# A change to a kernel

A Trainium2 kernel in raw Bass. Each change is traced through the code before it is run; then its result is given, and at the end why.

## The inputs

From the reference program:

~~~python
kernel_name = 'mk_vit_tower_d1_tok_img768_r4_c83518'
~~~

The reference program's inputs, by name, type and shape:

~~~text
x: float32 [64, 3, 224, 224]
L0_tok_W: float32 [192, 768]
L0_tok_b: float32 [192]
L0_attn_wq: float32 [192, 192]
L0_attn_bq: float32 [192]
L0_attn_wk: float32 [192, 192]
L0_attn_bk: float32 [192]
L0_attn_wv: float32 [192, 192]
L0_attn_bv: float32 [192]
L0_attn_wo: float32 [192, 192]
L0_attn_bo: float32 [192]
L0_ffn_Wg: float32 [192, 4]
L0_ffn_bg: float32 [4]
L0_ffn_W1: float32 [4, 192, 768]
L0_ffn_b1: float32 [4, 768]
L0_ffn_W2: float32 [4, 768, 192]
L0_ffn_b2: float32 [4, 192]
~~~

## The kernel

This version passes the check below. Parts that the changes do not touch are left out, as marked.

~~~python
from contextlib import ExitStack
import concourse.bass as bass
import numpy as np
from concourse import mybir
from concourse.alu_op_type import AluOpType as ALU
F32 = mybir.dt.float32
BF16 = mybir.dt.bfloat16
I32 = mybir.dt.int32
U32 = mybir.dt.uint32
ACT = mybir.ActivationFunctionType
AX = mybir.AxisListType
B, CH, IMG, PATCH = 64, 3, 224, 16
E, NH, HD = 192, 12, 16
NE, HID = 4, 768
SIDE = IMG // PATCH
TOK = SIDE * SIDE
NTOK = B * TOK
# ... lines 18 to 20 left out
GT = GI * TOK
# ... lines 22 to 24 left out
KC = E // 2
PJ = PD // 128
HG = KC // HD
HALF = GT // 2
CAP = 98 * 128
FT = 128
NFT = 102
LIST = NE * CAP + 4 * FT
FILLS = 12
ROW = E + 2
# ... lines 35 to 37 left out
NSPLIT = len(Q_PARTS)
SK = NSPLIT * HD
assert NTOK <= CAP and NTOK // FT + NE - 1 <= NFT and LIST % (128 * FILLS) == 0 and SK + 2 <= 128
# ... lines 41 to 80 left out
def body_jobs(kind):
    if kind == "prologue":
# ... lines 83 to 95 left out
KINDS = ["prologue", "first", "mid", "last", "tail"]
# ... lines 97 to 108 left out
def uses_before(kind, g, b):
    c = {k: TABLES[k][1][b] for k in KINDS}
    if kind == "prologue":
        return 0
    if kind == "first":
        return c["prologue"]
    if kind == "mid":
        return (g - 1) * c["mid"] + (c["prologue"] + c["first"])
    n = c["prologue"] + c["first"] + (NG - 2) * c["mid"]
    return n if kind == "last" else n + c["last"]
def wait(eng, sem, value):
    if not (isinstance(value, int) and value <= 0):
        eng.wait_ge(sem, value)
class Body:
    def __init__(self, kind, g, parity, earlier=None, earlier_prev=None):
        self.kind, self.g, self.parity = kind, g, parity
        self.earlier = g // 2 if earlier is None else earlier
        self.earlier_prev = (g - 1) // 2 if earlier is None else earlier_prev
        self.next = g + 1 if kind != "prologue" else 0
        self.next_par = 1 - parity if kind != "prologue" else 0
        self.steps = {"prologue": 0, "tail": 0}.get(kind, GI)
    def bank(self, i, job, arg):
        table = TABLES[self.kind][0]
        b, n = table[(i, job, arg)] if (i, job, arg) in table else table[(i - 1, job, arg)]
        return b, uses_before(self.kind, self.g, b) + n
    def jobs(self, i, slot):
        return [(j, a) for s, j, a in body_jobs(self.kind)[i] if s == slot]
    def finished(self, i, tile_of):
        prev = (tile_of == "wo" and i == 0) or (tile_of == "D" and i <= 1) or tile_of == "route"
        if self.kind == "tail":
            return NG - 1, (NG - 1) % 2, (NG - 1) // 2
        return (self.g - 1, 1 - self.parity, self.earlier_prev) if prev else (self.g, self.parity, self.earlier)
def all_bodies(eng, run):
    run(Body("prologue", 0, 0))
    run(Body("first", 0, 0))
    with eng.Fori(0, (NG - 2) // 2) as pair:
        run(Body("mid", pair * 2 + 1, 1, pair, pair))
        run(Body("mid", pair * 2 + 2, 0, pair + 1, pair))
    run(Body("last", NG - 1, 1))
    run(Body("tail", NG, 0))
def build(nc, xT, wtok, wqk, wv, wo, w1, b1, w2, btok, bqk, bv, bo, wg, bg, b2, rope_cos, rope_sin,
          ident_in, tri_in, ones_in, scan_mask, desc_in, base_in, tokid_in, tvec_in, out):
    rows_d = nc.dram_tensor("token_rows", (NTOK + 1, ROW), F32, kind="Internal").ap()
    parts_d = [nc.dram_tensor(f"parts{f}", (3, 2 * E, HALF), BF16, kind="Internal").ap() for f in range(2)]
    list_d = nc.dram_tensor("expert_lists", (LIST, 1), I32, kind="Internal").ap()
    with ExitStack() as whole:
        def sem(name):
            return whole.enter_context(nc.semaphore(name))
        def sb_in(ctx, name, shape, dt=F32):
            return ctx.enter_context(nc.sbuf_tensor(name, shape, dt))
        def sb(name, shape, dt=F32):
            return sb_in(whole, name, shape, dt)
        w1_sb = sb("w1_sb", [KC + 1, NE, 2, HID])
        w2_sb = sb("w2_sb", [128, NE, PJ, E])
        ident = sb("ident", [128, 128])
        identb = sb("identb", [128, 128], BF16)
        places = sb("places", [TP, NE])
        base_sb = sb("base_sb", [TP, NE])
        tvec = sb("tvec", [1, NFT])
        tile_expert = sb("tile_expert", [1, NFT], I32)
        tile_place = sb("tile_place", [1, NFT], I32)
        wtok_loaded = sem("wtok_loaded")
        loaded = sem("loaded")
        loaded2 = sem("loaded2")
        rows_stored = [sem(f"rows_stored{p}") for p in range(2)]
        filled = sem("filled")
        listed = [sem(f"listed{p}") for p in range(2)]
        consts_set = sem("consts_set")
        waits_passed = sem("waits_passed")
        def settle(eng):
            eng.sem_inc(waits_passed, 1)
        with ExitStack() as ctx:
            def s1(name, shape, dt=F32):
                return sb_in(ctx, name, shape, dt)
            wtok_sb = s1("wtok_sb", [128, PJ, E])
            wqk_sb = s1("wqk_sb", [KC + 1, 2, 2 * E])
            wv_sb = s1("wv_sb", [KC + 1, 2, E])
            wo_sb = s1("wo_sb", [KC + 1, 2, E])
            btok_sb = s1("btok_sb", [TP, E])
            wg_sb = s1("wg_sb", [TP, NE, E])
            bg_sb = s1("bg_sb", [TP, NE])
            cos_sb = s1("cos_sb", [TP, NT, 2, 4])
            sin_sb = s1("sin_sb", [TP, NT, 2, 4])
            tri = s1("tri", [TP, TP])
            ones = s1("ones", [TP, TP])
            mask_sb = s1("mask_sb", [TP, NE * NT])
            desc_sb = s1("desc_sb", [TP, NE])
            tok_now = s1("tok_now", [TP, 2, NT], I32)
            half_neg = s1("half_neg", [TP, 2])
            sentinels = s1("sentinels", [128, LIST // 128 // FILLS], I32)
            nowhere = s1("nowhere", [TP, 1], I32)
            zero_row = s1("zero_row", [1, ROW])
            x_sb = s1("x_sb", [128, NT, PJ, TP])
            h = s1("h", [TP, 2, NT, E])
            stats = s1("stats", [TP, 2, 6])
            mv = s1("mv", [TP, 2, 2])
            rstd = s1("rstd", [TP, 2, 1])
            hn = s1("hn", [TP, 2, E])
            hnT = s1("hnT", [KC + 1, 2, GT])
            qk = s1("qk", [TP, 2, 2 * E])
            rot = s1("rot", [TP, 2 * NH, 2, 4])
            qkT = s1("qkT", [KC, 4, TP])
            parts = [s1(f"part{n}", [KC, 4, GT], BF16) for n in range(3)]
            qst = s1("qst", [SK + 2, NH, GT], BF16)
            kst = s1("kst", [SK + 2, NH, GT], BF16)
            v_sb = s1("v_sb", [QC, 2, 2 * GI, NH, HD + 1])
            nmax = s1("nmax", [QC, 2, NH])
            nrest = s1("nrest", [QC, 2, NH])
            nparts = s1("nparts", [QC, 2, 2 * NH], BF16)
            nT = s1("nT", [2 * NH, TOK], BF16)
            prob = s1("prob", [QC, 4, 2, TOK])
            oT = s1("oT", [128, 3, TOK])
            rden = s1("rden", [QC, 2, NH])
            on = s1("on", [QC, 2, E])
            onT = s1("onT", [KC + 1, 2, GT])
            h2 = s1("h2", [TP, 2, NT, ROW])
            stats2 = s1("stats2", [TP, 2, 6])
            hn2 = s1("hn2", [TP, E])
            junk = s1("junk", [TP, NE, E])
            logit = s1("logit", [TP, NE, NT])
            top = s1("top", [TP, NT])
            pick = s1("pick", [TP, NE, NT])
            hot = s1("hot", [TP, NE, NT])
            seen = s1("seen", [TP, NE, NT])
            start = s1("start", [TP, NE])
            place = s1("place", [TP, NE, NT])
            place1 = s1("place1", [TP, NT])
            place_i = s1("place_i", [TP, 2, NT], I32)
            s_bank = [ctx.enter_context(nc.psum_tensor(f"s_bank{n}", [128, 512], F32)) for n in range(2)]
            st_bank = [ctx.enter_context(nc.psum_tensor(f"st_bank{n}", [128, 512], F32)) for n in range(2)]
            o_bank = ctx.enter_context(nc.psum_tensor("o_bank", [128, 512], F32))
            work = [ctx.enter_context(nc.psum_tensor(f"work{n}", [128, 512], F32)) for n in range(WORK_BANKS)]
            work_written = [sem(f"work_written{n}") for n in range(WORK_BANKS)]
            work_read = [sem(f"work_read{n}") for n in range(WORK_BANKS)]
            x_in = [sem(f"x_in{t}") for t in range(NT)]
            stats_made = sem("stats_made")
            mv_made = sem("mv_made")
            eps_added = sem("eps_added")
            rstd_made = sem("rstd_made")
            hn_made = sem("hn_made")
            rope_step = sem("rope_step")
            roped = sem("roped")
            split_step = sem("split_step")
            split_made = sem("split_made")
            parts_out = [sem(f"parts_out{f}") for f in range(2)]
            stacked = [sem(f"stacked{f}") for f in range(2)]
            s_written = sem("s_written")
            max_made = sem("max_made")
            nmax_step = sem("nmax_step")
            nparts_made = sem("nparts_made")
            shifted = sem("shifted")
            st_written = sem("st_written")
            exp_made = sem("exp_made")
            pv_written = sem("pv_written")
            o_read = sem("o_read")
            rden_made = sem("rden_made")
            h2_made = sem("h2_made")
            stats2_made = sem("stats2_made")
            mv2_made = sem("mv2_made")
            eps2_added = sem("eps2_added")
            rstd2_made = sem("rstd2_made")
            hn2_made = sem("hn2_made")
            logit_made = sem("logit_made")
            route_step = sem("route_step")
            seen_made = sem("seen_made")
            placed = sem("placed")
            o_cleared = sem("o_cleared")
            STACK_INC = 16 * 2 * NSPLIT
            HOT_STEPS, ROUTE_STEPS = 6, 11
            block = ctx.enter_context(nc.Block())
            @block.sync
            def _(sp):
                def load_x(group, t):
                    if isinstance(group, int):
                        src = xT[group * NT + t]
                    else:
                        src = xT.rearrange("(g t) p n -> g t p n", t=NT)[bass.ds(group, 1), t, :, :].rearrange(
                            "g p n -> (g p) n")
                    sp.dma_start(x_sb[:, t, :, :].rearrange("p j n -> p (j n)"), src).then_inc(x_in[t], 16)
                for t in range(2):
                    load_x(0, t)
                sp.dma_start(wtok_sb[:], wtok).then_inc(wtok_loaded, 16)
                consts = [(btok_sb, btok), (ident, ident_in), (wqk_sb[0:KC], wqk), (wqk_sb[KC:KC + 1, 1, :], bqk),
                          (cos_sb, rope_cos), (sin_sb, rope_sin), (wv_sb[0:KC], wv), (wv_sb[KC:KC + 1, 1, :], bv),
                          (wo_sb[0:KC], wo), (wo_sb[KC:KC + 1, 1, :], bo), (wg_sb, wg), (bg_sb, bg), (tri, tri_in), (ones, ones_in),
                          (mask_sb, scan_mask), (desc_sb, desc_in), (base_sb, base_in), (places, base_in),
                          (tok_now[:, 1, :], tokid_in), (tvec, tvec_in)]
                for dst, src in consts:
                    d = dst if isinstance(dst, bass.AP) else dst[tuple([slice(None)] * len(dst.shape))]
                    sp.dma_start(d, src).then_inc(loaded, 16)
# ... lines 299 to 313 stand in the diff
                    wait(sp, st_written, (group * GI + 2 * f - 2) * NH)
                    settle(sp)
                    cols = slice(f * HALF, (f + 1) * HALF)
                    wait(sp, stacked[f], group * STACK_INC)
                    for which in range(3):
                        sp.dma_start(parts_d[f][which].rearrange("(c p) t -> p c t", c=4),
                                     parts[which][:, :, cols]).then_inc(parts_out[f], 16)
                    sp.wait_ge(parts_out[f], (group + 1) * 48)
                    for n in range(NSPLIT):
                        for dst, a, which in ((qst, 0, Q_PARTS[n]), (kst, E, K_PARTS[n])):
                            sp.dma_start(dst[n * HD:(n + 1) * HD, :, cols],
                                         parts_d[f][which, a:a + E].rearrange("(h d) t -> d h t", d=HD)
                                         ).then_inc(stacked[f], 16)
                def shift(i, step):
                    b, n = step
                    sp.wait_ge(work_read[b], n + 1)
                    for s in range(2):
                        sp.dma_start(qst[SK + s:SK + s + 1, :, i * TOK:(i + 1) * TOK],
                                     nT[s * NH:(s + 1) * NH, :]
                                     ).then_inc(shifted, 16)
                def run(bd):
                    g = bd.g
                    if bd.kind == "prologue":
                        for t in range(NT):
# ... lines 338 to 343 stand in the diff
                        return
                    for i in range(GI):
                        if i == 0:
                            stack(g, 1)
                        if i == 2 and bd.kind != "last":
                            stack(g + 1, 0)
                        if i == 2 and bd.kind != "first":
                            store_rows(g - 1, 1 - bd.parity)
                        for t in A_TILES[i]:
                            if bd.kind == "last":
                                break
                            if isinstance(g, int) and g + 2 >= NG:
                                break
                            load_next(bd, i, t)
                        if not (bd.kind == "last" and i == 3):
                            shift((i + 1) % GI, bd.bank(i, "trM", 0))
                def load_next(bd, i, t):
                    b, n = bd.bank(i, "patchA", t)
                    sp.wait_ge(work_read[b], n + 1)
                    load_x(bd.next + 1, t)
                def store_rows(group, par):
                    sp.wait_ge(rstd2_made, group * NT + NT)
                    dst = (rows_d[0:NTOK].rearrange("(g t p) c -> g p t c", t=NT, p=TP)[group]
                           if isinstance(group, int) else
                           rows_d[0:NTOK].rearrange("(g t p) c -> g p t c", t=NT, p=TP)[bass.ds(group, 1)]
                           .rearrange("g p t c -> (g p) t c"))
                    sp.dma_start(dst, h2[:, par, :, :]).then_inc(rows_stored[par], 16)
                run(Body("prologue", 0, 0))
                run(Body("first", 0, 0))
                with sp.Fori(0, (NG - 2) // 2 - 1) as pair:
                    run(Body("mid", pair * 2 + 1, 1, pair, pair))
                    run(Body("mid", pair * 2 + 2, 0, pair + 1, pair))
                run(Body("mid", NG - 3, 1))
                run(Body("mid", NG - 2, 0))
                run(Body("last", NG - 1, 1))
                run(Body("tail", NG, 0))
                sp.wait_ge(rows_stored[0], 16 * (NG // 2 + 1))
                sp.wait_ge(rows_stored[1], 16 * (NG // 2 + 1))
                sp.wait_ge(loaded2, 48)
            @block.tensor
            def _(pe):
                def wait_read(bd, i, job, arg):
                    b, n = bd.bank(i, job, arg)
                    pe.wait_ge(work_read[b], n + 1)
                def begin(bd, i, job, arg):
                    b, n = bd.bank(i, job, arg)
                    wait(pe, work_read[b], n)
                    return work[b], work_written[b]
                def patchA(bd, i, t):
                    bank, written = begin(bd, i, "patchA", t)
                    pe.wait_ge(x_in[t], (bd.next + 1) * 16)
                    for j in range(PJ // 2):
                        pe.matmul(bank[0:TP, 0:E], x_sb[:, t, j, :], wtok_sb[:, j, :], start=(j == 0), stop=False)
                def patchB(bd, i, t):
                    b, _ = bd.bank(i, "patchA", t)
                    bank, written = work[b], work_written[b]
                    for j in range(PJ // 2, PJ):
                        mm = pe.matmul(bank[0:TP, 0:E], x_sb[:, t, j, :], wtok_sb[:, j, :],
                                       start=(j == 0), stop=(j == PJ - 1))
                    mm.then_inc(written, 1)
                def trH(bd, i, t):
                    T = bd.next * NT + t
                    if bd.kind == "prologue" and t == 0:
                        pe.wait_ge(loaded, 16 * N_CONSTS)
                        pe.wait_ge(consts_set, 9)
                        pe.wait_ge(o_cleared, 1)
                    bank, written = begin(bd, i, "trH", t)
                    pe.wait_ge(hn_made, T + 1)
                    tp = (bd.next_par + t) % 2
                    for c in range(2):
                        mm = pe.transpose(bank[0:KC, c * TP:(c + 1) * TP], hn[:, tp, c * KC:(c + 1) * KC],
                                          ident[0:TP, 0:TP])
                    mm.then_inc(written, 1)
                def qk_product(bd, i, t):
                    bank, written = begin(bd, i, "qk", t)
                    wait_read(bd, i, "trH", t)
                    for c in range(2):
                        mm = pe.matmul(bank[0:TP, 0:2 * E], hnT[0:KC + c, c, t * TP:(t + 1) * TP],
                                       wqk_sb[0:KC + c, c, :],
                                       start=(c == 0), stop=(c == 1))
                    mm.then_inc(written, 1)
                def trQ(bd, i, t):
                    T = bd.next * NT + t
                    bank, written = begin(bd, i, "trQ", t)
                    pe.wait_ge(roped, T + 1)
                    tp = (bd.next_par + t) % 2
                    for c in range(4):
                        mm = pe.transpose(bank[0:KC, c * TP:(c + 1) * TP], qk[:, tp, c * KC:(c + 1) * KC],
                                          ident[0:TP, 0:TP])
                    mm.then_inc(written, 1)
                def v_product(bd, i, m):
                    bank, written = begin(bd, i, "V", m)
                    wait_read(bd, i, "trH", NT - 1)
                    for k in range(2):
                        for c in range(2):
                            a = (2 * m + k) * QC
                            mm = pe.matmul(bank[0:QC, k * E:(k + 1) * E], hnT[0:KC + c, c, a:a + QC],
                                           wv_sb[0:KC + c, c, :],
                                           start=(c == 0), stop=(c == 1))
                    mm.then_inc(written, 1)
                def trO(bd, i, c, image):
                    bank, written = begin(bd, i, "trO", c)
                    pe.wait_ge(o_read, (image + 1) * 3)
                    for q in range(3):
                        mm = pe.transpose(bank[0:QC, q * 128:(q + 1) * 128], oT[:, q, c * QC:(c + 1) * QC],
                                          ident[:, :])
                    mm.then_inc(written, 1)
                def trN(bd, i, image):
                    bank, written = begin(bd, i, "trN", 0)
                    wait_read(bd, i, "trO", 1)
                    for c in range(2):
                        for k in range(2):
                            mm = pe.transpose(bank[0:KC, c * TOK + k * QC:c * TOK + (k + 1) * QC],
                                              on[:, k, c * KC:(c + 1) * KC], ident[0:QC, 0:QC])
                    mm.then_inc(written, 1)
                def wo_product(bd, i, tiles, image):
                    bank, written = begin(bd, i, "wo", tiles)
                    wait_read(bd, i, "trN", 0)
                    for n, t in enumerate(tiles):
                        for c in range(2):
                            mm = pe.matmul(bank[0:TP, n * E:(n + 1) * E], onT[0:KC + c, c, t * TP:(t + 1) * TP],
                                           wo_sb[0:KC + c, c, :], start=(c == 0), stop=(c == 1))
                    mm.then_inc(written, 1)
                def trM(bd, i, image):
                    bank, written = begin(bd, i, "trM", 0)
                    pe.wait_ge(nparts_made, image + 1)
                    narrow = bank[:, :].bitcast(BF16)
                    for k in range(2):
                        mm = pe.transpose(narrow[0:2 * NH, k * QC:(k + 1) * QC],
                                          nparts[:, k, :], identb[0:QC, 0:QC])
                    mm.then_inc(written, 1)
                def route(bd, i, group):
                    bank, written = begin(bd, i, "route", 0)
                    pe.wait_ge(seen_made, group + 1)
# ... lines 478 to 480 left out
                def scores(image, i, hd):
# ... lines 482 to 488 left out
                    for k in range(2):
                        mm = pe.matmul(s_bank[hd % 2][0:QC, k * TOK:(k + 1) * TOK],
                                       qst[0:SK, hd, a + k * QC:a + (k + 1) * QC], kst[0:SK, hd, a:a + TOK],
# ... lines 492 to 496 left out
                def scores_T(image, i, hd):
# ... lines 498 to 502 left out
                    for k in range(2):
                        mm = pe.matmul(st_bank[hd % 2][0:QC, k * TOK:(k + 1) * TOK],
                                       kst[:, hd, a + k * QC:a + (k + 1) * QC], qst[:, hd, a:a + TOK],
# ... lines 506 to 542 left out
                def run(bd):
                    groups_at[0] = bd.g
                    if bd.kind == "prologue":
# ... lines 546 to 572 left out
            def _(act):
                def copy(out_, in_):
                    return act.activation(out_, in_, ACT.Copy)
                def do_jobs(bd, i, slot, image):
                    for job, arg in bd.jobs(i, slot):
# ... lines 578 to 582 left out
                        if job == "trH":
                            ins = copy(hnT[0:KC, :, arg * TP:(arg + 1) * TP],
                                       bank[0:KC, 0:2 * TP].rearrange("p (c t) -> p c t", c=2))
# ... lines 586 to 593 left out
                        elif job == "trQ":
# ... lines 595 to 599 left out
                            view = bank[0:KC, 0:4 * TP].rearrange("p (c t) -> p c t", c=4)
                            copy(qkT[:, :, :], view)
                            copy(parts[0][:, :, arg * TP:(arg + 1) * TP], view).then_inc(read, 1)
                        elif job == "trN":
                            a = ((i - 1) % GI) * TOK
                            copy(onT[0:KC, :, a:a + TOK],
                                 bank[0:KC, 0:2 * TOK].rearrange("p (c t) -> p c t", c=2)).then_inc(read, 1)
# ... lines 607 to 615 left out
                def run(bd):
                    if bd.kind == "prologue":
# ... lines 618 to 645 left out
            def _(dve):
# ... lines 647 to 675 left out
                def residual(bd, i, tiles):
                    group, par, earlier = bd.finished(i, "wo")
                    bank, read, n = reader(bd, i, "wo", tiles)
                    dve.wait_ge(rows_stored[par], 16 * (earlier + 1))
# ... lines 680 to 721 left out
                def places_of(bd, i):
                    group, par, earlier = bd.finished(i, "route")
                    n = [HOT_STEPS]
                    def step(ins):
                        n[0] += 1
                        chain(ins, route_step, group * ROUTE_STEPS + n[0])
                    bank, read, m = reader(bd, i, "route", 0)
                    step(dve.tensor_tensor(start[:, :], bank[0:TP, 0:NE], places[:, :], ALU.add))
                    dve.tensor_tensor(places[:, :], bank[0:TP, NE:2 * NE], places[:, :], ALU.add).then_inc(read, 1)
                    dve.wait_ge(read, m + 1)
                    step(dve.tensor_tensor(place[:, :, :], seen[:, :, :], over_tiles(start[:, :]), ALU.add))
                    step(dve.tensor_tensor(place[:, :, :], place[:, :, :], hot[:, :, :], ALU.mult))
                    step(dve.tensor_reduce(place1[:, :], place[:, :, :].rearrange("p e t -> p t e"), AX.X, ALU.add))
                    dve.wait_ge(listed[par], earlier * (16 * NT) + 16)
                    step(dve.tensor_scalar(tok_now[:, par, :], tok_now[:, 1 - par, :], float(GT), None, ALU.add))
                    dve.tensor_copy(place_i[:, par, :], place1[:, :]).then_inc(placed, 1)
                    assert n[0] == ROUTE_STEPS
                def row_max(image, hd):
                    H = image * NH + hd
                    dve.wait_ge(s_written, H + 1)
                    if hd == 0:
                        wait(dve, nparts_made, image)
                    dve.tensor_reduce(nmax[:, :, hd], s_bank[hd % 2][0:QC, 0:2 * TOK].rearrange(
                        "p (k t) -> p k t", k=2), AX.X, ALU.max, negate=True).then_inc(max_made, 1)
                def split_max(image):
                    dve.wait_ge(max_made, (image + 1) * NH)
                    wait(dve, shifted, image * 32)
                    chain(dve.tensor_copy(nparts[:, :, 0:NH], nmax[:, :, :]), nmax_step, 2 * image + 1)
                    chain(dve.tensor_tensor(nrest[:, :, :], nmax[:, :, :], nparts[:, :, 0:NH], ALU.subtract),
                          nmax_step, 2 * image + 2)
                    dve.tensor_copy(nparts[:, :, NH:2 * NH], nrest[:, :, :]).then_inc(nparts_made, 1)
                def do_jobs(bd, i, slot, image):
                    for job, arg in bd.jobs(i, slot):
                        if job == "stats":
                            patch(bd, i, arg)
                        elif job == "norm":
                            norm(bd, arg)
                        elif job == "divide":
                            divide(bd, i, arg, image - 1)
                        elif job == "add":
                            residual(bd, i, arg)
                        elif job == "D":
                            logits(bd, i, arg)
                        elif job == "hot":
                            hot_experts(bd, i)
                        elif job == "place":
                            places_of(bd, i)
                        elif job == "negmax":
                            split_max(image + 1)
                def run(bd):
                    if bd.kind == "prologue":
                        do_jobs(bd, 0, 0, 0)
                        for hd in range(NH):
                            row_max(0, hd)
                        do_jobs(bd, 1, 0, -1)
                        return
                    if bd.kind == "tail":
                        for i in range(len(body_jobs(bd.kind))):
                            for slot in range(NH):
                                do_jobs(bd, i, slot, B)
                        return
                    for i in range(GI):
                        image = bd.g * GI + i
                        for slot in range(NH):
                            if not (bd.kind == "last" and i == GI - 1):
                                for hd in S_HEADS[slot]:
# ... lines 788 to 794 stand in the diff
                dve.wait_ge(loaded, 16 * N_CONSTS)
                dve.tensor_copy(identb[:, :], ident[:, :]).then_inc(consts_set, 1)
                all_bodies(dve, run)
            @block.gpsimd
            def _(pool):
                def power(dst, variance, s_eps, s_done, T, n):
                    settle(pool)
                    pool.tensor_scalar(dst, variance, EPS, None, ALU.add).then_inc(s_eps, n)
                    pool.wait_ge(s_eps, T + 1)
                    pool.tensor_tensor(dst, dst, half_neg[:, 0:n], ALU.pow).then_inc(s_done, n)
                def patch(bd, t):
                    T = bd.next * NT + t
                    tp = (bd.next_par + t) % 2
                    pool.wait_ge(mv_made, T + 1)
                    wait(pool, hn_made, T - 1)
                    power(rstd[:, tp, :], mv[:, tp, 1:2], eps_added, rstd_made, T, 1)
                def rope(bd, i, t):
                    T = bd.next * NT + t
                    b, n = bd.bank(i, "qk", t)
                    pool.wait_ge(work_read[b], n + 1)
                    view = qk[:, (bd.next_par + t) % 2, :].rearrange("p (h a d) -> p h a d", a=2, d=HD // 2)
                    first = view[:, :, :, 0:4]
                    def table(x):
                        return x[:, t, :, :].unsqueeze(1).to_broadcast([TP, 2 * NH, 2, 4])
                    wait(pool, roped, T)
                    pool.tensor_tensor(rot[:, :, :, :], first, table(sin_sb), ALU.mult).then_inc(rope_step, 1)
                    pool.wait_ge(rope_step, 3 * T + 1)
                    pool.tensor_tensor(first, first, table(cos_sb), ALU.mult).then_inc(rope_step, 1)
                    pool.wait_ge(rope_step, 3 * T + 2)
                    pool.tensor_tensor(first[:, :, 0, :], first[:, :, 0, :], rot[:, :, 1, :],
                                       ALU.add).then_inc(rope_step, 1)
                    pool.wait_ge(rope_step, 3 * T + 3)
                    pool.tensor_tensor(first[:, :, 1, :], first[:, :, 1, :], rot[:, :, 0, :],
                                       ALU.add).then_inc(roped, 1)
                def split(bd, i, t):
                    T = bd.next * NT + t
                    cols = slice(t * TP, (t + 1) * TP)
                    b, n = bd.bank(i, "trQ", t)
                    pool.wait_ge(work_read[b], n + 1)
                    pool.tensor_tensor(parts[1][:, :, cols], qkT[:, :, :], parts[0][:, :, cols], ALU.subtract)
                    pool.tensor_tensor(qkT[:, :, :], qkT[:, :, :], parts[0][:, :, cols],
                                       ALU.subtract).then_inc(split_step, 1)
                    pool.wait_ge(split_step, T + 1)
                    pool.tensor_tensor(parts[2][:, :, cols], qkT[:, :, :], parts[1][:, :, cols],
                                       ALU.subtract).then_inc(split_made, 1)
                def statistics2(bd, i, tiles):
                    group, par, _ = bd.finished(i, "wo")
                    T = group * NT + tiles[-1]
                    var = h2[:, par, tiles[0]:tiles[-1] + 1, E + 1]
                    pool.wait_ge(mv2_made, T + 1)
                    power(var, var, eps2_added, rstd2_made, T, len(tiles))
                def list_tokens(bd, i):
                    group, par, _ = bd.finished(i, "route")
                    pool.wait_ge(placed, group + 1)
                    settle(pool)
                    for t in range(NT):
                        pool.indirect_dma_start(
                            out=list_d, out_offset=bass.IndirectOffsetOnAxis(
                                ap=place_i[:, par, t:t + 1].bitcast(U32), axis=0),
                            in_=tok_now[:, par, t:t + 1], in_offset=None, bounds_check=LIST - 1,
                            oob_is_err=False).then_inc(listed[par], 16)
                def do_jobs(bd, i, slot):
                    for job, arg in bd.jobs(i, slot):
                        if job == "stats":
                            patch(bd, arg)
                        elif job == "qk":
                            rope(bd, i, arg)
                        elif job == "trQ":
                            split(bd, i, arg)
                        elif job == "add":
# ... lines 865 to 887 stand in the diff
        def s2(name, shape, dt=F32):
            return sb(name, shape, dt)
        count_i = s2("count_i", [1, 3, NE], I32)
        tiles_of = s2("tiles_of", [1, NE])
        tiles_f = s2("tiles_f", [1, 2, NE])
        past = s2("past", [1, 3, NFT])
        te = s2("te", [1, 3, NFT])
        idx = s2("idx", [128, NFT], I32)
        row_idx = s2("row_idx", [128, 2], I32)
        out_idx = s2("out_idx", [128, 2], I32)
        b2_sb = s2("b2_sb", [128, NE * E])
        got = s2("got", [128, 2, ROW])
        xn = s2("xn", [128, 2, E])
        hb = s2("hb", [128, 4, E])
        xnT = s2("xnT", [KC + 1, 2, 2, FT])
        act_h = s2("act_h", [128, 2, HID])
        hT = s2("hT", [128, PJ, FT])
        y = s2("y", [128, 2, E])
        h_bank = [whole.enter_context(nc.psum_tensor(f"h_bank{n}", [128, 2, 512], F32)) for n in range(2)]
        x_bank = whole.enter_context(nc.psum_tensor("x_bank", [128, 512], F32))
        t_bank = [whole.enter_context(nc.psum_tensor(f"t_bank{n}", [128, 512], F32)) for n in range(2)]
        y_bank = whole.enter_context(nc.psum_tensor("y_bank", [128, 512], F32))
        table_step = sem("table_step")
        table_made = sem("table_made")
        ones_set = sem("ones_set")
        b2_loaded = sem("b2_loaded")
        idx_in = [sem(f"idx_in{n}") for n in range(4)]
        row_idx_made = sem("row_idx_made")
        out_idx_made = sem("out_idx_made")
        gathered = [sem(f"gathered{p}") for p in range(2)]
        xn_made = sem("xn_made")
        hb_made = sem("hb_made")
        xT_written = sem("xT_written")
        xT_read = sem("xT_read")
        h_written = sem("h_written")
        gelu_made = sem("gelu_made")
        hT_written = sem("hT_written")
        hT_read = sem("hT_read")
        y_written = sem("y_written")
        y_made = sem("y_made")
        scattered = [sem(f"scattered{p}") for p in range(2)]
        def all_tiles(eng, run):
            for t in (0, 1):
                run(t, t, 0)
            with eng.Fori(0, (NFT - 6) // 4) as m:
                for j in range(2, 6):
                    run(m * 4 + j, j % 4, m + j // 4)
            for t in range(NFT - 4, NFT):
                run(t, t % 4, t // 4)
        def has_next(t, ahead=1):
            return not (isinstance(t, int) and t + ahead >= NFT)
        def has_former(t):
            return not (isinstance(t, int) and t == 0)
        def column(a, t):
            return a[:, t:t + 1] if isinstance(t, int) else a[:, bass.ds(t, 1)]
        def at(table, t):
            return table[0:1, t:t + 1] if isinstance(t, int) else table[0:1, bass.ds(t, 1)]
        block = whole.enter_context(nc.Block())
        @block.sync
        def _(sp):
            sp.dma_start(b2_sb[:], b2).then_inc(b2_loaded, 16)
            sp.wait_ge(table_made, 1)
            def run(t, slot, q):
                if not (isinstance(t, int) and t < 4):
                    sp.wait_ge(idx_in[slot], q * 16)
                place = sp.value_load(at(tile_place, t), min_val=0, max_val=LIST - FT)
                sp.dma_start(column(idx, t), list_d[bass.ds(place, FT), :]).then_inc(idx_in[slot], 16)
            for t in range(4):
                run(t, t, 0)
            with sp.Fori(1, NFT // 4) as m:
# ... lines 958 to 962 left out
        def _(pool):
            def gather(t, slot, q):
# ... lines 965 to 974 left out
                pool.indirect_dma_start(out=got[:, par, :], out_offset=None, in_=rows_d,
                                        in_offset=bass.IndirectOffsetOnAxis(
                                            ap=row_idx[:, par:par + 1].bitcast(U32), axis=0),
                                        bounds_check=NTOK, oob_is_err=False).then_inc(gathered[par], 16)
            def scatter(t, slot, k):
# ... lines 980 to 987 left out
                pool.indirect_dma_start(out=out,
                                        out_offset=bass.IndirectOffsetOnAxis(
                                            ap=out_idx[:, par:par + 1].bitcast(U32), axis=0),
                                        in_=y[:, par, :], in_offset=None, bounds_check=NTOK - 1,
                                        oob_is_err=False).then_inc(scattered[par], 16)
# ... lines 993 to 1004 left out
        def _(pe):
# ... lines 1006 to 1009 left out
            def tr_x(t, par):
                pe.wait_ge(xn_made, t + 1)
                wait(pe, xT_read, t)
                for c in range(2):
                    mm = pe.transpose(x_bank[0:KC, c * FT:(c + 1) * FT], xn[:, par, c * KC:(c + 1) * KC],
                                      ident[:, :])
                mm.then_inc(xT_written, 1)
            def up(t, par, e):
                pe.wait_ge(xT_read, t + 1)
                wait(pe, gelu_made, t - 1)
                for f in range(2):
                    for c in range(2):
                        rows = KC + c
                        mm = pe.matmul(h_bank[par][:, f, 0:HID // 2], xnT[0:rows, par, c, :],
                                       w1_sb[0:rows, bass.ds(e, 1), c, f * (HID // 2):(f + 1) * (HID // 2)]
# ... lines 1025 to 1034 left out
            def down(t, e):
                wait(pe, y_made, t)
                for j in range(PJ):
                    if j % 3 == 0:
                        pe.wait_ge(hT_read, 2 * t + 1 + j // 3)
                    mm = pe.matmul(y_bank[:, 0:E], hT[:, j, :],
                                   w2_sb[:, bass.ds(e, 1), j, :].rearrange("p e n -> p (e n)"),
# ... lines 1042 to 1059 left out
        def _(act):
            act.wait_ge(ones_set, 1)
            def read_x(t, par):
                act.wait_ge(xT_written, t + 1)
                wait(act, h_written, t - 1)
                act.activation(xnT[0:KC, par, :, :], x_bank[0:KC, 0:2 * FT].rearrange("p (c t) -> p c t", c=2),
# ... lines 1066 to 1077 left out
        def _(dve):
# ... lines 1079 to 1105 left out
            dve.memset(xnT[KC:KC + 1, :, :, :], 1.0).then_inc(ones_set, 1)
            def read_row(t, slot, k, e):
# ... lines 1108 to 1113 left out
                dve.tensor_tensor(hb[:, slot, :], got[:, par, 0:E], b2_sb[:, bass.ds(e * E, E)],
# ... lines 1115 to 1145 left out
N_CONSTS = 20
def kernel(x, L0_tok_W, L0_tok_b, L0_attn_wq, L0_attn_bq, L0_attn_wk, L0_attn_bk, L0_attn_wv, L0_attn_bv,
# ... lines 1148 to 1155 left out
    tokens = np.asarray(x).reshape(B, CH, SIDE, PATCH, SIDE, PATCH).transpose(0, 2, 4, 1, 3, 5).reshape(NTOK, PD)
# ... lines 1157 to 1165 left out
    arrays = dict(
        xT=tokens.reshape(NTOK // TP, TP, PJ, 128).transpose(0, 3, 2, 1).reshape(NTOK // TP, 128, PJ * TP),
# ... lines 1168 to 1171 left out
        w1=np.asarray(L0_ffn_W1).reshape(NE, 2, KC, HID).transpose(2, 0, 1, 3),
        b1=np.asarray(L0_ffn_b1).reshape(1, NE, HID),
        w2=np.asarray(L0_ffn_W2).reshape(NE, PJ, 128, E).transpose(2, 0, 1, 3),
# ... lines 1175 to 1197 left out
    args["out"] = nc.dram_tensor("out_dram", (NTOK, E), F32, kind="ExternalOutput").ap()
# ... lines 1199 to 1201 left out
~~~

## The check

Each version is built for the chip and then run in the instruction-level simulator with its race detector on. The run must end, and the outputs must be finite and agree with the reference within bounds. A version can fail by a data race, a semaphore race, a deadlock, NaN or inf, wrong values, a read of memory that it has not written, or a refusal by the build. The simulator fills memory that was never written with NaN and refuses most reads of bytes that still belong to an earlier tile.

## Change 1, to the kernel above

~~~diff
--- before.py
+++ after.py
@@ -299,15 +299,16 @@
                 assert len(consts) == N_CONSTS
                 for t in range(2, NT):
                     load_x(0, t)
-                sp.dma_start(w1_sb[0:KC], w1).then_inc(loaded2, 16)
-                sp.dma_start(w1_sb[KC:KC + 1, :, 1, :], b1).then_inc(loaded2, 16)
-                sp.dma_start(w2_sb[:], w2).then_inc(loaded2, 16)
-                sp.wait_ge(consts_set, 9)
-                for f in range(FILLS):
-                    sp.dma_start(list_d.rearrange("(f p n) o -> f p (n o)", f=FILLS, p=128)[f],
-                                 sentinels[:]).then_inc(filled if f else rows_stored[0], 16)
-                sp.wait_ge(filled, 16 * (FILLS - 1))
-                sp.dma_start(rows_d[NTOK:NTOK + 1, :], zero_row[:]).then_inc(rows_stored[1], 16)
+                def prepare_phase2():
+                    sp.dma_start(w1_sb[0:KC], w1).then_inc(loaded2, 16)
+                    sp.dma_start(w1_sb[KC:KC + 1, :, 1, :], b1).then_inc(loaded2, 16)
+                    sp.dma_start(w2_sb[:], w2).then_inc(loaded2, 16)
+                    sp.wait_ge(consts_set, 9)
+                    for f in range(FILLS):
+                        sp.dma_start(list_d.rearrange("(f p n) o -> f p (n o)", f=FILLS, p=128)[f],
+                                     sentinels[:]).then_inc(filled if f else rows_stored[0], 16)
+                    sp.wait_ge(filled, 16 * (FILLS - 1))
+                    sp.dma_start(rows_d[NTOK:NTOK + 1, :], zero_row[:]).then_inc(rows_stored[1], 16)
                 def stack(group, f):
                     wait(sp, split_made, group * NT + (4 if f == 0 else 7))
                     settle(sp)
@@ -338,6 +339,7 @@
                             load_next(bd, 0, t)
                         stack(0, 0)
                         shift(0, bd.bank(1, "trM", 0))
+                        prepare_phase2()
                         return
                     if bd.kind == "tail":
                         store_rows(NG - 1, (NG - 1) % 2)
@@ -788,7 +790,6 @@
                                     row_max(image + 1, hd)
                             do_jobs(bd, i, slot, image)
                 dve.memset(o_bank[:, :], 0.0).then_inc(o_cleared, 1)
-                dve.memset(kst[SK:SK + 2, :, :], 1.0).then_inc(consts_set, 1)
                 dve.memset(hnT[KC:KC + 1, :, :], 1.0).then_inc(consts_set, 1)
                 dve.memset(onT[KC:KC + 1, :, :], 1.0).then_inc(consts_set, 1)
                 dve.memset(v_sb[:, :, :, :, HD:HD + 1].rearrange("p a b h o -> p (a b h) o"), 1.0).then_inc(consts_set, 1)
@@ -865,23 +866,29 @@
                             statistics2(bd, i, arg)
                         elif job == "list":
                             list_tokens(bd, i)
+                def prepare_lists():
+                    for par in range(2):
+                        pool.indirect_dma_start(
+                            out=list_d, out_offset=bass.IndirectOffsetOnAxis(ap=nowhere[:, :].bitcast(U32), axis=0),
+                            in_=nowhere[:, :], in_offset=None, bounds_check=LIST - 1,
+                            oob_is_err=False).then_inc(listed[par], 16)
+                    pool.wait_ge(rows_stored[0], 16)
+                    pool.wait_ge(filled, 16 * (FILLS - 1))
                 def run(bd):
                     for i in range(len(body_jobs(bd.kind))):
                         for slot in range(NH):
                             do_jobs(bd, i, slot)
+                    if bd.kind == "prologue":
+                        prepare_lists()
+                pool.memset(kst[SK:SK + 2, :, :], 1.0).then_inc(consts_set, 1)
                 pool.memset(half_neg[:, :], -0.5).then_inc(consts_set, 1)
                 pool.memset(zero_row[:, :], 0.0).then_inc(consts_set, 1)
                 pool.memset(nowhere[:, :], LIST).then_inc(consts_set, 1)
                 pool.memset(sentinels[:, :], NTOK).then_inc(consts_set, 1)
                 pool.wait_ge(loaded, 16 * N_CONSTS)
                 pool.wait_ge(consts_set, 9)
-                for par in range(2):
-                    pool.indirect_dma_start(
-                        out=list_d, out_offset=bass.IndirectOffsetOnAxis(ap=nowhere[:, :].bitcast(U32), axis=0),
-                        in_=nowhere[:, :], in_offset=None, bounds_check=LIST - 1,
-                        oob_is_err=False).then_inc(listed[par], 16)
-                pool.wait_ge(rows_stored[0], 16)
-                pool.wait_ge(filled, 16 * (FILLS - 1))
+                pool.wait_ge(loaded, 16 * N_CONSTS)
+                pool.wait_ge(consts_set, 9)
                 all_bodies(pool, run)
                 pool.wait_ge(listed[0], 16 * NT * (NG // 2) + 16)
                 pool.wait_ge(listed[1], 16 * NT * (NG // 2) + 16)
~~~

### Trace

1. The hunks, in order.
- Hunk 1 (sync): the loads of `w1_sb`, `w2_sb` (`loaded2`), `sp.wait_ge(consts_set, 9)`, the 12 sentinel fills of `list_d` (`filled`, `rows_stored[0]`) and the `zero_row` store (`rows_stored[1]`) move into `prepare_phase2()`.
- Hunk 2 (sync): `prepare_phase2()` is called at the end of the prologue body, after `stack(0, 0)` and `shift(0, ...)`.
- Hunk 3 (vector): `dve.memset(kst[SK:SK + 2, :, :], 1.0)` and its `consts_set` increment are removed.
- Hunk 4 (gpsimd): the two `nowhere` scatters (`listed[par]`) and the waits on `rows_stored[0]` and `filled` move into `prepare_lists()`, called after the prologue's jobs. The `kst` memset is added as the first pool instruction. The waits on `loaded` and `consts_set` are repeated.

2. Count of `consts_set`. Before: the vector engine gave `kst`, `hnT`, `onT`, `v_sb`, `identb` = 5, and pool gave `half_neg`, `zero_row`, `nowhere`, `sentinels` = 4, total 9. After: vector 4, pool 5, total 9. Every printed wait asks for 9, the full count, so no subset of increments can meet it. The repeated pool waits ask for values already passed and add nothing.

3. Is the new operand legal on GpSimd? `kst` is an SBUF tile from `s1`, BF16, shape `[SK + 2, NH, GT]`, so the ban on PSUM does not apply. The start partition is `SK = NSPLIT * HD`; `Q_PARTS` stands in lines 35 to 37, which are left out, so `SK` is a multiple of 16 with `SK + 2 <= 128` and no more can be computed. `KC = 96` gives the other memsets a start of 96. The Trainium skill, "GPSIMD Engine Reference", lists `memset` among the engine's memory operations and gives core k partitions 16k to 16k+15, so two partitions from a multiple of 16 lie in one core. On a start-partition limit for a pool memset the Trainium skill does not say; this point stays open as a small build risk.

4. Who reads `kst[SK:SK + 2]`, and is the write ordered before it? `scores_T` reads `kst[:, hd, ...]`, all `SK + 2` rows, on the tensor engine. In the prologue `trH` with `t == 0` executes `pe.wait_ge(consts_set, 9)`, which needs the memset's own completion increment. The prologue is the first body of `all_bodies`, so each later matmul issues behind that line. `stack` writes `dst[n * HD:(n + 1) * HD]` for n up to `NSPLIT - 1`, rows 0 to `SK - 1`, disjoint from the memset's rows. The pool neighbour is the `half_neg` memset, a different tile. No pool instruction reads `kst`, so the warning about Q7 cores running ahead of each other has no pair to bite on.

5. The wait that left the head of the sync stream: `sp.wait_ge(consts_set, 9)` no longer precedes `load_next`, `stack(0, 0)` and `shift(0, ...)`. Do these touch constant bytes? `load_next` writes `x_sb` after `work_read[b]`. `stack` reads `parts` after `split_made >= 4` and writes rows below `SK`. `shift` writes `qst[SK + s]` from `nT` after `work_read[b]`. None is a memset target; `sentinels` and `zero_row` are read only inside `prepare_phase2`, behind the same wait.

6. Can the new placement close a cycle? Sync prologue needs: `work_read` of `patchA`, `split_made >= 4` from pool's `split`, and `work_read` of `trM`. Pool's prologue jobs now start right after `loaded >= 320` and `consts_set >= 9`, and they wait on `mv_made`, `hn_made` and `work_read` only. `prepare_lists` comes after all of them and waits for `rows_stored[0] >= 16` and `filled >= 176`, which sync issues after `shift(0, ...)`. The question is whether `shift(0)` needs pool work from beyond the prologue. Its chain is `trM`, `nparts_made >= 1`, `split_max(0)`, `max_made >= 12`, `row_max(0, hd)`, `scores`, `stacked[0]`, `split_made >= 4`. The vector prologue holds this chain: `do_jobs(bd, 0, 0, 0)`, twelve `row_max(0, hd)`, then `do_jobs(bd, 1, 0, -1)` with `split_max(-1 + 1)`. `split_made >= 4` comes from `split` at T = 0 to 3 with `bd.next = 0`, and `bd.next` is 0 only in the prologue. Pool therefore supplies it before it blocks. The job tables (lines 83 to 95) and the tensor prologue are left out; the printed lines show no cycle.

7. First uses of `rows_stored`. Body "first": g = 0, parity 0, `earlier = 0`. `residual` at i of 1 or more waits `rows_stored[0] >= 16`, met by fill f = 0. Sync issues that fill before body "first", with no dependence on it. Could another increment meet the value? `store_rows(0, 0)` is the next one on that semaphore, in mid g = 1 at i = 2, behind `rstd2_made >= NT`, which follows the residual that consumed the 16. For parity 1: mid g = 1, `earlier = pair = 0`, waits `rows_stored[1] >= 16`, met by the `zero_row` store; `store_rows(1, 1)` needs `rstd2_made >= 2 * NT`. A middle trip, g = 4, `earlier = 2`, waits for 48 = fill + groups 0 and 2. The final waits `16 * (NG // 2 + 1)` see the same totals as before.

8. Pool's own wait `rows_stored[0] >= 16`: could `store_rows(0, 0)` supply it? That store needs `rstd2_made`, which pool itself increments in `statistics2`, after `prepare_lists` returns. Only the fill can meet it. `filled >= 176` is 11 × 16, all increments that semaphore ever gets.

9. Fills against real list writes. `list_tokens` scatters into `list_d` from pool in bodies after the prologue, hence after both waits of `prepare_lists`. The Trainium skill, "DMA: Bandwidth & Descriptors", says the order between two DMAs comes from the issuing engine waiting for the earlier one's full completion count; these two waits cover f = 0 and f = 1 to 11.

10. The `nowhere` scatters against the fills. They name `list_d` as output and are issued before the two waits, so they may overlap the fills. Their indices are `LIST` = 4 × 12544 + 512 = 50688, above `bounds_check=LIST - 1` = 50687, with `oob_is_err=False`, so no byte of `list_d` is written. `nowhere` is set before `pool.wait_ge(consts_set, 9)`.

11. `listed[par]`. `places_of` waits for `earlier * (16 * NT) + 16`; the first trip asks for 16. The dummy scatter supplies it, and `list_tokens` for that parity needs `placed >= group + 1`, incremented after that wait. The closing totals `16 * NT * (NG // 2) + 16` are unchanged.

12. `w1_sb`, `w2_sb`. They are read in the second block only. Sync ends the first block with `sp.wait_ge(loaded2, 48)`, three DMAs of 16, all issued in the prologue. `rows_d[NTOK]` is covered by the final `rows_stored[1]` wait.

13. Weighing. No printed line yields a race, an ambiguous wait or a cycle. The riskiest new access is the pool memset of `kst[SK:SK + 2]`, whose ordering is closed by `pe.wait_ge(consts_set, 9)` in `trH`; its legality at start partition `SK` is the open point of step 3. The next risk, pool blocking in `prepare_lists`, is closed by `split_made >= 4` arising within the prologue. The version is expected to pass.

Verdict before the run: it passes the check (chance of passing: 82 in 100).

### Result

The version failed with a data race.

~~~text
RaceCondition: Serialization hazard (Pool instruction with Q7 core 0 writing SBUF partitions 96-111 then Pool instruction with Q7 core 6 writing SBUF partitions 96-111): the earlier instruction is Pool instruction #5 and engine Pool is only synchronized with Pool instructions through #4 when the current instruction issues; two Q7 cores both reading, or both writing, the same 16 SBUF partitions at the same time can corrupt data and hang the Pool engine (seen on trn2 hardware). Make the Pool engine wait for the earlier instruction's completion before it issues the current one.
Earlier instruction:
I-7703 :  PL Memset out=[dt.bfloat16@kst_set+903168:[[9408, 2], [1, 9408]]] mode=Const constant=16256  update:S[consts_set]++1
Current instruction:
I-7704 :  PL Memset out=[dt.float32@half_neg_set:[[2, 112], [1, 2]]] mode=Const constant=3204448256  update:S[consts_set]++1
~~~

## Trying a fix

The earlier instruction, I-7703, is the added `kst` memset: offset 903168 is 96 rows of 9408 elements, so `SK` is 96. A Pool operand's cores are counted from its start partition, hence core 0 writes partitions 96 and 97. The current instruction, I-7704, fills `half_neg` on 112 partitions from 0, so core 6 writes 96-111. Different tiles do not help, and both issue without a wait between them. Moving the `kst` line to Pool set this off; the `nowhere` and `sentinels` memsets also reach partition 96. A repair that keeps these memsets on Pool must separate `kst` from all three by completion. A wait for 1 after `kst` could be met by vector increments. Placing `kst` last behind `consts_set >= 8` requires all eight other increments: four vector, four Pool.

~~~diff
--- before.py
+++ after.py
@@ -881,11 +881,10 @@
                     if bd.kind == "prologue":
                         prepare_lists()
-                pool.memset(kst[SK:SK + 2, :, :], 1.0).then_inc(consts_set, 1)
                 pool.memset(half_neg[:, :], -0.5).then_inc(consts_set, 1)
                 pool.memset(zero_row[:, :], 0.0).then_inc(consts_set, 1)
                 pool.memset(nowhere[:, :], LIST).then_inc(consts_set, 1)
                 pool.memset(sentinels[:, :], NTOK).then_inc(consts_set, 1)
-                pool.wait_ge(loaded, 16 * N_CONSTS)
-                pool.wait_ge(consts_set, 9)
+                pool.wait_ge(consts_set, 8)
+                pool.memset(kst[SK:SK + 2, :, :], 1.0).then_inc(consts_set, 1)
                 pool.wait_ge(loaded, 16 * N_CONSTS)
                 pool.wait_ge(consts_set, 9)
~~~

The ninth increment is issued only after the wait for 8, so that wait proves the four other Pool memsets complete; the retained wait for 9 then protects later Pool work. The four vector increments need only the loads, so no cycle arises. Readers still wait for 9. The remaining risk is a hidden fault in the moved fills, especially in the left-out prologue; the printed dependency chain shows none, which makes a pass likely. Chance of passing: 88 in 100.

The patched version passed the check.

The run confirms that the ordered memsets no longer trip the check and that the moved fills and scatters pass with them; it was not run on a chip. The patch cures the fault with more order than the pair needs: `consts_set >= 8` also makes the `kst` memset wait for four vector increments, and through `identb` for the loads. That overlap is given up. The change's moves all stay, as does the `kst` memset on Pool.

## Why change 1 failed

The deciding rule comes from the message: two Q7 cores must not both read, or both write, the same 16 partitions at once, whatever the tiles. Cores are counted from the start partition of each instruction's operand.

Before the change the four pool memsets also ran without waits between them, but all start at partition 0, so each block of 16 belonged to one core throughout. `kst` was set by `dve.memset`, outside the Q7 cores.

The message reports that such a pair can corrupt data and hang the engine, as seen on trn2. The failing version was not run on a chip either.

The trace in hindsight. Step 4 visited the pair and dismissed it: "The pool neighbour is the `half_neg` memset, a different tile. No pool instruction reads `kst`, so the warning about Q7 cores running ahead of each other has no pair to bite on." It assumed that only shared bytes and a read make a hazard. Step 3 took the core from the absolute partition and never compared cores across neighbours. That map fails here, because the operand does not start at partition 0. Step 13 carries the miss on in "No printed line yields a race": the adjacent memsets of `kst` and `half_neg` are printed, and the wait in `trH` orders the tensor engine's read, not these two writes.

The value of `SK` was not needed. The printed code shows a pool memset starting at a nonzero multiple of 16, followed without a wait by four that start at 0, among them `sentinels` over all 128 partitions. Some unordered overlap between different cores was certain.

Step 3's "gives the other memsets a start of 96" holds, among the printed memsets, only for `hnT`, `onT` and, in the second block, `xnT`, all set by the vector engine. Its build risk did not arise; the patched version keeps the memset on pool. Step 6 says that pool's prologue jobs wait on `mv_made`, `hn_made` and `work_read` only; the code also waits on `eps_added`, `rope_step`, `roped` and `split_step`. Pool increments those itself, so the conclusion about cycles is not harmed. The counts 9, 176, 48 and 50688 recount correctly.

To carry over. For pool instructions whose operands start at different partitions, count the cores of each from its own start. Where two of them both read, or both write, the same 16 partitions through different cores, even on different tiles, look for a wait on the earlier one's completion before the later one issues.
